# A change to a kernel

A Trainium2 kernel in raw Bass. Each change is traced through the code before it is run; then its result is given, and at the end why.

## The inputs

From the reference program:

~~~python
kernel_name = 'mk_recurrent_d2_jaxref_r8_782e93'
~~~

The reference program's inputs, by name, type and shape:

~~~text
L0_attn_x: float32 [8, 512, 128]
L0_attn_Wq: float32 [128, 128]
L0_attn_bq: float32 [128]
L0_attn_Wk: float32 [128, 128]
L0_attn_bk: float32 [128]
L0_attn_Wv: float32 [128, 128]
L0_attn_bv: float32 [128]
L0_attn_Wf: float32 [128, 128]
L0_attn_bf: float32 [128]
L0_ffn_centroids: float32 [64, 128]
L0_ffn_expert_biases: float32 [64]
L0_ffn_Ws_up: float32 [128, 64]
L0_ffn_Ws_down: float32 [64, 128]
L0_ffn_W_up: float32 [64, 128, 64]
L0_ffn_W_down: float32 [64, 64, 128]
L1_attn_W: float32 [512, 128]
L1_attn_b: float32 [512]
L1_attn_ln_w: float32 [128]
L1_attn_ln_b: float32 [128]
L1_ffn_router_w: float32 [8, 128]
L1_ffn_w1: float32 [8, 128, 512]
L1_ffn_w2: float32 [8, 512, 128]
~~~

## The kernel

This version passes the check below. Parts that the changes do not touch are left out, as marked.

~~~python
import numpy as np
import concourse.bass as bass
from concourse import mybir
from contextlib import ExitStack
ALU = mybir.AluOpType
ACT = mybir.ActivationFunctionType
AX = mybir.AxisListType
F32 = mybir.dt.float32
BF16 = mybir.dt.bfloat16
I32 = mybir.dt.int32
F16 = mybir.dt.float16
P = 128
D = 128
BATCH, SEQ = 8, 512
NTOK = BATCH * SEQ
TOK = 512
TILES = TOK // P
PASSES = BATCH // 2
# ... lines 19 to 22 left out
SCALE = 8.0
LN_EPS = 1e-5
E0, K0 = 64, 8
E1, K1 = 8, 2
CAPACITY = int(1.25 * NTOK * K1 / E1) + 1
UNITS = 32
CT = 11
CR = -(-CAPACITY // CT)
PLACES = CT * CR
REC = D + 2 * E1
NOWHERE = 1 << 20
WS = 64.0
QS = 16.0
# ... lines 36 to 52 left out
    def first(self):
        return isinstance(self.i, int) and self.i == 0 and self.p == 0
# ... lines 55 to 60 left out
def passes(eng, body):
    body(0)
    with eng.Fori(1, PASSES - 1) as i:
        body(i)
    body(PASSES - 1)
def apart(eng):
    eng.nop(nofuse=True)
UPC = (1, 4)
# ... lines 69 to 75 stand in the diff
LAG = 4
CHUNK = 8
JOBS = 2 * UNITS // CHUNK
YS = WS * WS
RAWS = 4
class Ahead:
    def __init__(self, nc, ctx):
        def sb(name, shape, dt=F32):
            return ctx.enter_context(nc.sbuf_tensor("p_" + name, shape, dt))
        def sem(name):
            return ctx.enter_context(nc.semaphore("p_" + name))
        self.gates = sb("gates", [P, SLOTS * GROUP, TOK])
# ... lines 88 to 91 left out
        self.sT = sb("sT", [P, TOK])
# ... lines 93 to 97 left out
        self.gate_in = [sem(f"gate_in{k}") for k in range(SLOTS)]
# ... lines 99 to 108 left out
def chunk(j):
    layer = int(j > JOBS)
    k = j - layer * (JOBS + 1)
    return layer, k % 2, slice(k // 2 * CHUNK, k // 2 * CHUNK + CHUNK), k % RAWS, (layer * JOBS + k) // RAWS + 1
def load_chunk(sp, io, pre, j):
    layer, side, units, k, _ = chunk(j)
    src = io[("up", "down")[side] + str(layer)]
    sp.dma_start(pre.raw[:, k], src[:, units, :]).then_inc(pre.raw_in[k], 16)
# ... lines 117 to 124 left out
def split_weights(dve, pre, j):
    def lift(j, side, layer, src, part):
        high, low = ((pre.wuh, pre.wul), (pre.wdh, pre.wdl))[side]
        dve.tensor_scalar(high[layer][part], src, WS, None, ALU.mult).then_inc(pre.wsplit, 1)
# ... lines 129 to 136 left out
    layer, side, units, k, order = chunk(j)
    dve.wait_ge(pre.raw_in[k], 16 * order)
    lift(j + layer, side, layer, pre.raw[:, k], (slice(None), units, slice(None)))
def attention_phase(nc, io, scratch, ident, consts_ready, pre):
    with ExitStack() as ctx:
        def sb(name, shape, dt=F32):
            return ctx.enter_context(nc.sbuf_tensor(name, shape, dt))
        def sem(name):
            return ctx.enter_context(nc.semaphore(name))
# ... lines 146 to 156 left out
        stats = sb("a_stats", [P, TILES, 6])
        meanvar = sb("a_meanvar", [P, TILES, 2])
        rstd = sb("a_rstd", [P, TILES, 1])
        vareps = sb("a_vareps", [P, TILES, 1])
        cvareps = sb("a_cvareps", [P, 1])
        neghalf = sb("a_neghalf", [P, TILES])
        xnT = sb("a_xnT", [P, TOK])
# ... lines 164 to 184 left out
        cmv = sb("a_cmv", [P, 2])
        crstd = sb("a_crstd", [P, 1])
        cn = sb("a_cn", [P, D])
        cT = sb("a_cT", [P, TOK])
        sT, s_out = pre.sT, pre.s_out
# ... lines 190 to 207 left out
        ln_eps, c_eps = sem("a_ln_eps"), sem("a_c_eps")
        ln_stats, ln_aggr, ln_rstd = sem("a_ln_stats"), sem("a_ln_aggr"), sem("a_ln_rstd")
        xn_ready = sem("a_xn_ready")
        misc_full, misc_free = sem("a_misc_full"), sem("a_misc_free")
        first_part, split, xsplit = sem("a_first_part"), sem("a_split"), sem("a_xsplit")
        x_out = sem("a_x_out")
# ... lines 214 to 229 left out
        c_stats, c_aggr, c_rstd, cn_done = (sem(f"a_c_{n}") for n in ("stats", "aggr", "rstd", "norm"))
# ... lines 231 to 253 left out
        def slot(s, tau, kt):
# ... lines 255 to 271 left out
        def period(f):
            def body(i):
                for p in range(2):
                    for tau in range(TILES):
                        f(Stage(i, p), tau)
# ... lines 277 to 299 left out
        def _(sp):
# ... lines 301 to 401 left out
            def step(s, tau):
                n, m = s.next(), s.after_next()
                more, further = not s.last(), not s.ending()
# ... lines 405 to 438 left out
        def _(pool):
# ... lines 440 to 517 left out
            def step(s, tau):
                n, m, more, further = s.next(), s.after_next(), not s.last(), not s.ending()
# ... lines 520 to 544 left out
        def _(act):
# ... lines 546 to 588 left out
            def step(s, tau):
                for kt in range(KT):
                    for g in range(NG):
# ... lines 592 to 594 left out
                        act.activation(probs[:, kt % 2, g, :], score[:, g % 2, :], ACT.Exp,
                                       scale=SCALE / (QS * QS)
# ... lines 597 to 719 left out
        def _(dve):
# ... lines 721 to 809 left out
            def bias_rows():
# ... lines 811 to 823 left out
                for a in range(3):
                    r = slice(32 * a, 32 * a + 1)
                    for side in range(2):
                        dve.tensor_scalar(brows[r, side], bpart[a][r, side].unsqueeze(1).broadcast_to([1, TILES, D]),
                                          1.0, None, ALU.mult).then_inc(b_parts, 1)
            def scaled_weights():
                dve.wait_ge(qk_w_in, 32)
                for side, w in enumerate((wq, wk)):
                    dve.tensor_scalar(wscaled[side][:], w[:], QS, None, ALU.mult).then_inc(w_scaled, 1)
# ... lines 833 to 853 left out
            def step(s, tau):
                n, m, more, further = s.next(), s.after_next(), not s.last(), not s.ending()
# ... lines 856 to 891 left out
                        split_weights(dve, pre, (tau - 2) * KT + kt)
            passes(dve, period(step))
            split_weights(dve, pre, JOBS)
            last = Stage(PASSES - 1, 1)
# ... lines 896 to 908 stand in the diff
DVE_USES = [u for u in USES[0] if u in DVE_USES]
ACT_USES = [u for u in USES[0] if u in ACT_USES]
POOL_AT = {"rstd": 8, "crstd": 25}
SENT_AT = (27, 29, 31)
SENT_LATER = (1, 3, 5, 7, 9)
SENDS = len(SENT_AT) + len(SENT_LATER)
PER = {"unit": NQ, "gate": (2 * 16 * GROUPS // SLOTS, 0), "once": (1, 0), "prep": (1, 0),
       "st_in": (32, 0), "ep_in": (32, 0), "m_full": (len(USES[0]), 0), "x_out": (16, 0),
       "act_rel": (len(ACT_USES), 0), "dve_rel": (len(DVE_USES), 0), "dma": (16, 0),
       "tiles": (TILES, 0), "logits": (1, 0), "sent": (16 * SENDS, 0)}
class Turn(Stage):
    def __init__(self, layer, i, p):
        Stage.__init__(self, i, p)
        self.layer = layer
    def n(self, counter, k):
        return self.layer * BATCH * PER[counter][0] + self.at(PER[counter][self.layer], k)
    def half(self, counter, k):
        return self.layer * PASSES * PER[counter][0] + self.own(PER[counter][self.layer], k)
    def first(self):
        return self.layer == 0 and Stage.first(self)
# ... lines 929 to 932 left out
            return Turn(0, self.i, 1)
        return None if self.ending() else Turn(0, self.i + 1, 0)
    def after_next(self):
        return None if self.ending() else Turn(0, self.i + 1, self.p)
# ... lines 937 to 950 stand in the diff
            for q in range(NQ[0]):
                if unit:
                    unit(s, q)
                if not s.first():
# ... lines 955 to 965 stand in the diff
        def sb(name, shape, dt=F32):
            return ctx.enter_context(nc.sbuf_tensor("m_" + name, shape, dt))
        def sem(name):
            return ctx.enter_context(nc.semaphore("m_" + name))
        wuh, wul, wdh, wdl = pre.wuh, pre.wul, pre.wdh, pre.wdl
        xh, xl = [pre.xh, sb("xh1", [P, TOK], F16)], [pre.xl, sb("xl1", [P, TOK], F16)]
        gates, gate_in = pre.gates, pre.gate_in
        sT = [sb(f"sT{p}", [P, TOK]) for p in range(2)]
# ... lines 974 to 980 stand in the diff
        neghalf = sb("neghalf", [P, TILES, 1])
        stats, mv = sb("stats", [P, TILES, 6]), sb("mv", [P, TILES, 2])
        cstats, cmv = sb("cstats", [P, TILES, 6]), sb("cmv", [P, TILES, 2])
        vareps, rstd, cvareps, crstd = (sb(n, [P, TILES, 1]) for n in ("vareps", "rstd", "cvareps", "crstd"))
        rec = [sb(f"rec{p}", [P, TILES, REC]) for p in range(2)]
# ... lines 986 to 1000 stand in the diff
        hps = ctx.enter_context(nc.psum_tensor("m_h", [P, max(HBANKS), 512], F32))
        yps = ctx.enter_context(nc.psum_tensor("m_y", [P, 512], F32))
        mps = ctx.enter_context(nc.psum_tensor("m_m", [P, NBANKS + 1, 512], F32))
        def cell_of(first, width):
            return mps[:, ROUTER, TILES * first:TILES * (first + width)].rearrange("p (t e) -> p t e", t=TILES)
        lg, both = cell_of(0, E1), cell_of(E1, E1)
        equal, rated = ([cell_of(E1 * (2 + 2 * k + j), E1) for j in range(K1)] for k in range(2))
        others = sb("others", grid)[:]
        picks = sb("picks", [P, K1, TILES, E1])
        chosen = [picks[:, k] for k in range(K1)]
        weighed = [cell_of(7 * E1, E1), sb("weighed1", grid)[:]]
        best = [sb("best0", [P, TILES, 1])[:], cell_of(8 * E1, 1)]
        share = [cell_of((8 + k) * E1 + 1, 1) for k in range(K1)]
# ... lines 1014 to 1026 stand in the diff
        lg_full = sem("lg_full")
        ln_stats, ln_aggr, ln_eps, ln_rstd = (sem("ln_" + n) for n in ("stats", "aggr", "eps", "rstd"))
        xn_ready, xn_out = sem("xn_ready"), sem("xn_out")
        placing, sent = sem("placing"), [sem(f"sent{p}") for p in range(2)]
        gate_lin, scan_done = sem("gate_lin"), sem("scan_done")
        z_done, h_done = sem("z_done"), sem("h_done")
        c_stats, c_aggr, c_eps, c_rstd = (sem("c_" + n) for n in ("stats", "aggr", "eps", "rstd"))
# ... lines 1034 to 1040 stand in the diff
        PER.update(top=(TOPS, 0), shares=(SHARES, 0), counting=(COUNTS, 0), placing=(PLACING, 0))
        def bank(b, name):
            return mps[:, USES[b.layer].index(name) % NBANKS, :]
        JOB_AT = {(0, 0, 0, 8): 0, (0, 0, 0, 16): 1, (0, 0, 0, 24): 2, (0, 0, 1, 12): 3, (0, 1, 0, 12): 4,
                  (0, 1, 1, 12): 5, (0, 2, 0, 12): 6, (0, 2, 1, 12): 7}
        def job_at(s, q):
            return JOB_AT.get((s.layer, s.i, s.p, q)) if isinstance(s.i, int) else None
        block = ctx.enter_context(nc.Block())
        @block.sync
        def _(sp):
# ... lines 1051 to 1053 left out
            def load_ep(s):
                sp.dma_start(sT[s.p][:], scratch["s0"][:, s.tokens()]).then_inc(ep_in[s.p], 16)
                x_t = io["x"].rearrange("(n p) d -> p n d", p=P)
                sp.dma_start(xres[s.p][:], x_t[:, s.tiles(), :]).then_inc(ep_in[s.p], 16)
# ... lines 1058 to 1064 left out
            def unit(s, q):
                if q < UNITS and q % GROUP == GROUP - 1:
                    g = q // GROUP + SLOTS
                    to = s if g < GROUPS else s.following()
                    if to:
                        sp.wait_ge(mul_done, s.n("unit", q + 1))
# ... lines 1071 to 1073 left out
                if k is not None and k + RAWS < JOBS:
                    sp.wait_ge(wsplit, 2 * (JOBS + 1 + k) + 4)
                    load_chunk(sp, io, pre, JOBS + 1 + k + RAWS)
            def follow(b, q):
                nxt = b.after_next()
                if q == 0 and nxt:
# ... lines 1080 to 1088 stand in the diff
                        load_ep(nxt)
                if q == 12:
                    sp.wait_ge(xn_ready, b.n("tiles", TILES))
                    apart(sp)
                    out_t = scratch["xn1"].rearrange("(n p) d -> p n d", p=P)
                    sp.dma_start(out_t[:, b.tiles(), :], rec[b.p][:, :, 0:D]).then_inc(xn_out, 16)
                if q == 32:
                    sp.wait_ge(act_rel, b.n("act_rel", ACT_USES.index("sR") + 1))
# ... lines 1097 to 1103 stand in the diff
            sp.wait_ge(xn_out, 16 * BATCH)
            sp.wait_ge(s_out, 16 * BATCH)
            for p in range(2):
                sp.wait_ge(sent[p], 16 * SENDS * PASSES)
        @block.gpsimd
        def _(pool):
            pool.memset(ones[:], 1.0).then_inc(cst, 1)
            pool.memset(earlier[:], 1.0).then_inc(cst, 1)
            pool.iota(token[:], [[P, NTOK // P]], base=0, channel_multiplier=1,
                      allow_small_or_imprecise_dtypes=True).then_inc(cst, 1)
            pool.wait_ge(cst, 2)
            pool.affine_select(out=earlier[:], in_=earlier[:], compare_op=ALU.is_ge, fill=0.0, base=-1,
# ... lines 1116 to 1126 stand in the diff
                    apart(pool)
                t, k = j // K1, j % K1
                to = bass.IndirectOffsetOnAxis(slot[b.p][:, TILES * k + t:TILES * k + t + 1], 0)
                pool.indirect_dma_start(scratch["slots"], to, rec[b.p][:, t, :], None,
                                        bounds_check=E1 * PLACES - 1, oob_is_err=False).then_inc(sent[b.p], 16)
            def further(b, q):
                if q in SENT_LATER:
                    send(b, len(SENT_AT) + SENT_LATER.index(q))
            def follow(b, q):
                if q in SENT_AT:
# ... lines 1137 to 1145 stand in the diff
            run_stages(pool, unit, follow, further=further)
            for q in range(NQ[0]):
                follow(LAST, q)
                further(LAST.back(), q)
            for q in SENT_LATER:
                further(LAST, q)
        @block.scalar
        def _(act):
            def high_part(s, q):
                k, r, r0 = s.place(q), RING[s.layer], rows(q)
# ... lines 1156 to 1162 stand in the diff
                h = hps[0:rows(q), k % HBANKS[s.layer], :]
                act.activation(h, h, ACT.Silu, scale=1.0 / WS).then_inc(silu_done, 1)
                if q:
                    high_part(s, q - 1)
                elif not s.first():
                    b = s.back()
                    high_part(b, NQ[b.layer] - 1)
            def follow(b, q):
# ... lines 1171 to 1179 stand in the diff
                        if not b.first():
                            act.wait_ge(shared_out, b.n("shares", 0))
                        act.activation(tgap[:], gap[:], ACT.Tanh, scale=0.5).then_inc(tgap_done, 1)
                        continue
                    act.wait_ge(m_full, b.n("m_full", USES[0].index(name) + 1))
                    src = bank(b, name)
                    if name == "xnT":
# ... lines 1187 to 1199 stand in the diff
                                           ).then_inc(act_rel, 1)
                    elif name == "sR":
                        if not b.first():
                            act.wait_ge(s_out, b.n("dma", 0))
                        act.activation(srow[:].rearrange("p t d -> p (t d)"), src, ACT.Copy).then_inc(act_rel, 1)
                    elif name == "nT":
                        act.activation(src, src, ACT.Tanh, scale=lnw[:], bias=lnb[:]).then_inc(h_done, 1)
            act.wait_ge(w_in, 16 * W_LOADS)
            act.activation(bgh[:, 0:3], bg[:, 0:3], ACT.Copy, scale=0.5).then_inc(bias_done, 1)
            act.activation(bgh[:, 3:4], bg[:, 3:4], ACT.Copy).then_inc(bias_done, 1)
            act.wait_ge(bias_done, 2)
            run_stages(act, unit, follow)
            high_part(LAST, NQ[0] - 1)
            for q in range(NQ[0]):
                follow(LAST, q)
        @block.tensor
# ... lines 1216 to 1222 stand in the diff
                    pe.wait_ge(wsplit, 2 * JOBS + 4)
                if q == 0 and not s.first():
                    pe.wait_ge(g_done, s.n("once", 0))
                pe.matmul(yps[:], wdh[n][0:r0, q, :], hidh[0:r0, r, :], start=(q == 0), stop=False)
                pe.matmul(yps[:], wdl[n][0:r0, q, :], hidh[0:r0, r, :], start=False, stop=False)
                pe.matmul(yps[:], wdh[n][0:r0, q, :], hidl[0:r0, r, :], start=False, stop=(q == NQ[n] - 1)
                          ).then_inc(dn_done, 1)
            def unit(s, q):
                n, k = s.layer, s.place(q) % HBANKS[s.layer]
                if q == 0:
                    pe.wait_ge(st_in[s.p], s.half("st_in", 32))
                if s.first() and q < UNITS and q % CHUNK == 0:
# ... lines 1235 to 1243 stand in the diff
                pe.matmul(dst, low, xh[s.p][:], start=False, stop=True).then_inc(up_done, 1)
                if q >= LAG:
                    down(s, q - LAG)
                elif not s.first():
                    b = s.back()
                    down(b, NQ[b.layer] - LAG + q)
            def bank_free(b, name):
                order = USES[0]
                k = order.index(name)
                same = [j for j in range(len(order)) if j % NBANKS == k % NBANKS]
                prev = k < NBANKS
# ... lines 1255 to 1261 stand in the diff
            def follow(b, q):
                if q == PE_AT["logits"]:
                    pe.wait_ge(act_rel, b.n("act_rel", ACT_USES.index("xnT") + 1))
                    if not b.first():
                        pe.wait_ge(dve_rel, b.n("dve_rel", 0))
                    for t in range(TILES):
                        op = pe.matmul(lg[:, t, :], xnT[:, t * P:t * P + P], rw[:], start=True, stop=True)
                    op.then_inc(lg_full, 1)
                for name in [u for u in USES[b.layer] if PE_AT[u] == q]:
                    dst = bank(b, name)
                    bank_free(b, name)
                    if name == "prodT":
                        pe.wait_ge(prod_done, b.n("once", 1))
                        for t in range(TILES):
                            op = pe.transpose(dst[:, t * P:t * P + P], prod[:, t * P:t * P + P], ident[:])
                    elif name == "xnT":
                        pe.wait_ge(xn_ready, b.n("tiles", TILES))
# ... lines 1279 to 1282 left out
                    elif name == "rank":
                        pe.wait_ge(shared_out, b.n("shares", SHARES))
# ... lines 1285 to 1293 left out
                    elif name == "cT":
                        pe.wait_ge(scan_done, b.n("prep", 1))
                        for t in range(TILES):
                            op = pe.transpose(dst[:, t * P:t * P + P], cell[:, t * P:t * P + P], ident[:])
                    elif name == "sR":
                        pe.wait_ge(dve_rel, b.n("dve_rel", DVE_USES.index("nT") + 1))
                        for t in range(TILES):
                            op = pe.transpose(dst[:, t * P:t * P + P], s1[:, t * P:t * P + P], ident[:])
                    elif name == "nT":
                        pe.wait_ge(dve_rel, b.n("dve_rel", DVE_USES.index("cT") + 1))
# ... lines 1304 to 1309 left out
            for k in range(LAG):
                down(LAST, NQ[0] - LAG + k)
            for q in range(NQ[0]):
                follow(LAST, q)
        @block.vector
        def _(dve):
            def unit(s, q):
                k, r, r0 = s.place(q), RING[s.layer], rows(q)
                dve.wait_ge(silu_done, s.n("unit", q + 1))
# ... lines 1319 to 1335 stand in the diff
                for name in steps_at(DVE_AT, q):
                    if name == "prod":
                        dve.wait_ge(g_done, b.n("once", 1))
# ... lines 1339 to 1383 stand in the diff
                        if not b.first():
                            dve.wait_ge(m_full, b.n("m_full", 0))
# ... lines 1386 to 1395 stand in the diff
                        if not b.first():
                            dve.wait_ge(c_rstd, b.n("prep", 0))
                        apart(dve)
                        for t in range(TILES):
                            dve.bn_stats(cstats[:, t, :], bank(b, "cT")[:, t * P:t * P + P]).then_inc(c_stats, 1)
                    elif name == "caggr":
                        dve.wait_ge(c_stats, b.n("tiles", TILES))
# ... lines 1403 to 1410 stand in the diff
                            dve.wait_ge(m_full, b.n("m_full", 0))
                        for t in range(TILES):
                            op = dve.tensor_scalar(cn[:, t, :], bank(b, "cT")[:, t * P:t * P + P], cmv[:, t, 0:1],
                                                   crstd[:, t, :], ALU.subtract, ALU.mult)
                        op.then_inc(dve_rel, 1)
                    elif name in ("top0", "top1"):
                        k = int(name[-1])
                        n = 6 * k
                        src = others if k else lg
                        if k:
                            dve.wait_ge(top, b.n("top", 6))
                        else:
                            dve.wait_ge(lg_full, b.n("logits", 1))
                        dve.tensor_reduce(best[k], src, AX.X, ALU.max).then_inc(top, 1)
                        dve.wait_ge(top, b.n("top", n + 1))
                        dve.tensor_tensor(equal[k], src, wide(best[k]), ALU.is_equal).then_inc(top, 1)
                        dve.wait_ge(top, b.n("top", n + 2))
                        dve.tensor_tensor(rated[k], equal[k], priority[:].broadcast_to(grid), ALU.mult
                                          ).then_inc(top, 1)
                        dve.wait_ge(top, b.n("top", n + 3))
                        dve.tensor_reduce(prior[k], rated[k], AX.X, ALU.max).then_inc(top, 1)
                        dve.wait_ge(top, b.n("top", n + 4))
# ... lines 1433 to 1438 stand in the diff
                        else:
                            dve.wait_ge(top, b.n("top", 5))
                            dve.scalar_tensor_tensor(others, chosen[0], -3.0e38, lg, ALU.mult, ALU.add
                                                     ).then_inc(top, 1)
                    elif name == "share":
                        dve.wait_ge(tgap_done, b.n("prep", 1))
                        for k, sign in enumerate((0.5, -0.5)):
                            dve.tensor_scalar(share[k], tgap[:], sign / YS, 0.5 / YS, ALU.mult, ALU.add
                                              ).then_inc(shared_out, 1)
                        for k in range(K1):
                            dve.wait_ge(shared_out, b.n("shares", 1 + 2 * k))
                            dve.tensor_tensor(weighed[k], chosen[k], wide(share[k]), ALU.mult
                                              ).then_inc(shared_out, 1)
                        dve.wait_ge(shared_out, b.n("shares", 4))
# ... lines 1453 to 1468 stand in the diff
                        dve.wait_ge(dve_rel, b.n("dve_rel", DVE_USES.index("rank") + 1))
                        dve.tensor_tensor(placed, ranked.unsqueeze(1).broadcast_to([P, K1, TILES, E1]), picks[:], ALU.mult
                                          ).then_inc(counting, 1)
                        dve.wait_ge(counting, b.n("counting", 1))
                        dve.tensor_reduce(place[:], placed, AX.X, ALU.add).then_inc(placing, 1)
# ... lines 1474 to 1480 stand in the diff
                        dve.wait_ge(counting, b.n("counting", 2))
                        dve.tensor_tensor(taken[:], taken[:], both[:, 0:1, :], ALU.add).then_inc(counting, 1)
            dve.memset(neghalf[:], -0.5).then_inc(dcst, 1)
            dve.memset(taken[:], 0.0).then_inc(dcst, 1)
            for e in range(E1):
# ... lines 1486 to 1492 stand in the diff
NB = len(BLOCKS)
FC = UPC[1]
ALL = E1 * NB
XLAG = 3
XBANKS = 4
XRING = 5
XBUFS = 3
PIECES = NTOK // (TILES * P)
PBUFS = 4
def expert_phase(nc, io, scratch, ident, pre):
    with ExitStack() as ctx:
        def sb(name, shape, dt=F32):
            return ctx.enter_context(nc.sbuf_tensor("e_" + name, shape, dt))
        def sem(name):
            return ctx.enter_context(nc.semaphore("e_" + name))
        def ps(name, shape):
            return ctx.enter_context(nc.psum_tensor("e_" + name, shape, F32))
# ... lines 1510 to 1512 left out
        hidh, hidl = sb("hidh", [P, XRING, 512], F16), sb("hidl", [P, XRING, 512], F16)
        yT = [sb(f"yT{k}", [P, 512]) for k in range(2)]
        yrow = [sb(f"yrow{k}", [CR, n, D]) for k, (_, n) in enumerate(BLOCKS)]
        kept = {n: sb(n, [P, PIECES, TILES * D]) for n in ("x1", "s1", "xn1")}
# ... lines 1517 to 1519 left out
        hps, yps = ps("h", [P, XBANKS, 512]), ps("y", [P, 2, 512])
# ... lines 1521 to 1523 left out
        up_done, silu_done, hi_done, lo_done, dn_done = (sem(n + "_done") for n in ("up", "silu", "hi", "lo", "dn"))
# ... lines 1525 to 1528 left out
        base_done, sum_full, g_done, scaled_done, added = (sem(n) for n in ("base", "sum", "g", "scaled", "added"))
# ... lines 1530 to 1540 left out
        def _(sp):
# ... lines 1542 to 1555 left out
            for b in range(NB):
                sp.wait_ge(put[b], put_by(b, E1))
# ... lines 1558 to 1591 left out
        def _(act):
# ... lines 1593 to 1622 left out
            for n in range(PIECES):
                act.wait_ge(sum_full, n + 1)
                bank = hps[:, n % XBANKS, :]
                act.activation(bank, bank, ACT.Silu).then_inc(g_done, 1)
        @block.tensor
        def _(pe):
# ... lines 1629 to 1678 left out
            for n in range(PIECES):
# ... lines 1680 to 1683 left out
                bank = hps[:, n % XBANKS, :]
# ... lines 1685 to 1688 left out
        def _(dve):
# ... lines 1690 to 1695 left out
            def result_rows(B):
# ... lines 1697 to 1700 left out
                share = rows_in[e % XBUFS][:, t0:t0 + nt, D + e:D + e + 1]
# ... lines 1702 to 1717 left out
            for n in range(PIECES):
# ... lines 1719 to 1721 left out
                bank = hps[:, n % XBANKS, :]
                dve.tensor_tensor(scaled[n % 2], bank, kept["s1"][:, n, :], ALU.mult).then_inc(scaled_done, 1)
# ... lines 1724 to 1726 left out
                dve.scalar_tensor_tensor(done[n % PBUFS], scaled[n % 2], 0.5, kept["x1"][:, n, :], ALU.mult, ALU.add
                                         ).then_inc(added, 1)
def build_program(nc, io):
    def dram(name, shape, dt=F32):
        return nc.dram_tensor("t_" + name, shape, dt, kind="Internal").ap()
# ... lines 1732 to 1754 left out
def kernel(**inputs):
# ... lines 1756 to 1778 left out
    io = {k: nc.dram_tensor(k, v.shape, mybir.dt.from_np(v.dtype), kind="ExternalInput").ap()
          for k, v in arrays.items()}
    io["out"] = nc.dram_tensor("out", [NTOK, D], F32, kind="ExternalOutput").ap()
# ... lines 1782 to 1784 left out
~~~

## The check

Each version is built for the chip and then run in the instruction-level simulator with its race detector on. The run must end, and the outputs must be finite and agree with the reference within bounds. A version can fail by a data race, a semaphore race, a deadlock, NaN or inf, wrong values, a read of memory that it has not written, or a refusal by the build. The simulator fills memory that was never written with NaN and refuses most reads of bytes that still belong to an earlier tile. The race detector takes semaphore waits and drains, with what follows from them, as order. Queue order serves between TensorE's matmuls and transposes, except in the row-tile case below; on another engine it does not order a compute instruction's write after an earlier compute instruction's read, whatever the distance. It also counts as data races, when nothing orders them, two engines on one PSUM bank and 32-partition quadrant, reads included; two matmuls from different row tiles of one tiling mode into one bank and quadrant; and two Pool instructions in which different Q7 cores both read or both write the same 16 partitions, the cores being counted from each operand's start partition. A wait on an engine's compute instruction covers its earlier compute instructions. Most reads of SBUF or PSUM bytes last written under another tensor's name are refused, padding included.

## Change 1, to the kernel above

~~~diff
--- before.py
+++ after.py
@@ -69,7 +69,7 @@
 GROUP = 2
 GROUPS = UNITS // GROUP
 SLOTS = E1 // GROUP
-HBANKS = (3, 4)
+HBANKS = (4, 4)
 NQ = (UNITS + 1, UNITS)
 SHARED = D // 2
 RING = (6, 8)
@@ -896,13 +896,14 @@
             for work in (context, denominators, context_stats, context_meanvar, context_vareps):
                 work(last, TILES - 1)
 USES = (["prodT", "xnT", "f", "i", "z", "o", "rank", "cT", "nT", "sR"], [])
-DVE_USES = ["prodT", "z", "rank", "cT", "nT"]
-ACT_USES = [u for u in USES[0] if u not in DVE_USES]
+DVE_USES = ["rank", "cT", "nT"]
+HELD = ["prodT", "f", "z"]
+ACT_USES = [u for u in USES[0] if u not in DVE_USES + HELD]
 NBANKS = 2
 ROUTER = NBANKS
 PE_AT = {"prodT": 6, "xnT": 13, "logits": 14, "f": 15, "i": 16, "z": 17, "o": 18, "rank": 22, "cT": 23,
          "nT": 29, "sR": 32}
-ACT_AT = {"g": 3, "xnT": 13, "f": 15, "i": 16, "z": 17, "o": 18, "share": 19, "nT": 29, "sR": 32}
+ACT_AT = {"g": 3, "x1": 8, "xnT": 13, "f": 15, "i": 16, "z": 17, "o": 18, "share": 19, "nT": 29, "sR": 32}
 DVE_AT = {"prod": 4, "xadd": 6, "stats": 7, "norm": 10, "top0": 15, "lin_f": 16, "top1": 18,
           "iz": 19, "scan": 20, "share": 21, "slots": 24, "cstats": 24, "caggr": 25, "cnorm": 27, "s1": 30}
 USES = (sorted(USES[0], key=lambda u: (PE_AT[u], USES[0].index(u))), USES[1])
@@ -937,14 +938,19 @@
     def second(self):
         return Stage.first(Turn(0, self.i, 1 - self.p)) and self.p == 1
     def place(self, q):
-        return self.p * NQ[self.layer] + q
+        return (2 * self.i + self.p) * NQ[self.layer] + q
     def tiles(self):
         return bass.ds(self.i * (2 * TILES) + self.p * TILES, TILES)
 def rows(q):
     return P if q < UNITS else SHARED
 def steps_at(table, q):
     return [k for k, v in table.items() if v == q]
-def run_stages(eng, unit, follow, written_out=False, further=None):
+DVE_LOW = (4, 10, 16, 22, 28)
+def low_count(u):
+    stage, q = divmod(u, NQ[0])
+    on_dve = stage * len(DVE_LOW) + sum(k <= q for k in DVE_LOW)
+    return (u + 1 - on_dve, on_dve)
+def run_stages(eng, unit, follow, further=None):
     def body(i):
         for p in range(2):
             s = Turn(0, i, p)
@@ -955,11 +961,8 @@
                     follow(s.back(), q)
                     if further and not s.second():
                         further(s.back().back(), q)
-    if written_out:
-        for i in range(PASSES):
-            body(i)
-    else:
-        passes(eng, body)
+    for i in range(PASSES):
+        body(i)
 LAST = Turn(0, PASSES - 1, 1)
 def mixture_phase(nc, io, scratch, ident, pre):
     with ExitStack() as ctx:
@@ -974,7 +977,7 @@
         xres = [sb(f"xres{p}", [P, TILES, D]) for p in range(2)]
         hid = sb("hid", [P, RING[0], TOK])
         hidh, hidl = sb("hidh", [P, RING[0], TOK], F16), sb("hidl", [P, RING[0], TOK], F16)
-        gT, prod = sb("gT", [P, TOK]), sb("prod", [P, TOK])
+        prod = sb("prod", [P, TOK])
         xnew = sb("xnew", [P, TILES, D])
         wg, bg, bgh = pre.wg, pre.bg, sb("bgh", [P, 4])
         lnw, lnb, rw = pre.lnw, pre.lnb, pre.rw
@@ -986,15 +989,14 @@
         slot = [sb(f"slot{p}", [P, K1 * TILES], I32) for p in range(2)]
         token = sb("token", [P, NTOK // P, 1])
         xnT, srow = sb("xnT", [P, TOK]), sb("srow", [P, TILES, D])
-        tg = {g: sb("tanh_" + g, [P, TOK]) for g in "fio"}
+        tg = {g: sb("tanh_" + g, [P, TOK]) for g in "io"}
         gate_f = sb("gate_f", [P, TOK])
-        iz, cell, s1 = (sb(n, [P, TOK]) for n in ("iz", "cell", "s1"))
+        cell, s1 = (sb(n, [P, TOK]) for n in ("cell", "s1"))
         cn = sb("cn", [P, TILES, D])
         grid = [P, TILES, E1]
         priority = sb("priority", [P, 1, E1])
         gap, tgap = sb("gap", [P, TILES, 1]), sb("tgap", [P, TILES, 1])
         over, place = sb("over", grid), sb("place", [P, K1, TILES])
-        start_of = sb("start_of", [P, K1, TILES])
         selh = sb("selh", grid, BF16)
         taken = sb("taken", [P, 1, E1], BF16)
         ones, earlier = sb("ones", [P, P], BF16), sb("earlier", [P, P], BF16)
@@ -1014,13 +1016,17 @@
         priors = sb("priors", [P, K1, TILES, 1])
         prior = [priors[:, k] for k in range(K1)]
         ranked = cell_of(10 * E1, E1)
+        second = cell_of(6 * E1, E1)
+        start_of = mps[:, ROUTER, 14 * E1 * TILES:14 * E1 * TILES + K1 * TILES].rearrange("p (k t) -> p k t", k=K1)
         placed = mps[:, ROUTER, 12 * E1 * TILES:(12 + K1) * E1 * TILES].rearrange("p (k t e) -> p k t e", k=K1, t=TILES)
         w_in, wsplit = pre.w_in, pre.wsplit
         cst, dcst = sem("cst"), sem("dcst")
         st_in = [pre.st_in, sem("st_in")]
         ep_in = [sem(f"ep_in{p}") for p in range(2)]
         up_done, dn_done = sem("up_done"), sem("dn_done")
-        silu_done, mul_done, hi_done, lo_done = (sem(n + "_done") for n in ("silu", "mul", "hi", "lo"))
+        silu_done, mul_done, hi_done = (sem(n + "_done") for n in ("silu", "mul", "hi"))
+        lo_done = (sem("pool_lo_done"), sem("dve_lo_done"))
+        x_added, x_kept, f_done, iz_done = (sem(n) for n in ("x_added", "x_kept", "f_done", "iz_done"))
         g_done, prod_done, x_out = sem("g_done"), sem("prod_done"), sem("x_out")
         m_full = sem("m_full")
         act_rel, dve_rel = sem("act_rel"), sem("dve_rel")
@@ -1034,7 +1040,7 @@
         bias_done, s_out = sem("bias_done"), sem("s_out")
         top, tgap_done, shared_out, counting = (sem(n) for n in ("top", "tgap", "shares", "counting"))
         W_LOADS = 5
-        TOPS = 6 + 5 + 1
+        TOPS = 6 + 5 + 2
         PLACING = 5
         SHARES = 2 + 2 + 1 + 1
         COUNTS = 3
@@ -1080,9 +1086,8 @@
                     sp.wait_ge(up_done, b.n("unit", NQ[b.layer]))
                     apart(sp)
                     load(nxt)
-                if q == 7:
-                    sp.wait_ge(dve_rel, b.n("dve_rel", 1))
-                    apart(sp)
+                if q == 9:
+                    sp.wait_ge(x_kept, b.n("once", 1))
                     out_t = scratch["x1"].rearrange("(n p) d -> p n d", p=P)
                     sp.dma_start(out_t[:, b.tiles(), :], xnew[:]).then_inc(x_out, 16)
                     if nxt:
@@ -1097,7 +1102,7 @@
                     apart(sp)
                     out_t = scratch["s1"].rearrange("(n p) d -> p n d", p=P)
                     sp.dma_start(out_t[:, b.tiles(), :], srow[:]).then_inc(s_out, 16)
-            run_stages(sp, unit, follow, written_out=True)
+            run_stages(sp, unit, follow)
             for q in range(NQ[0]):
                 follow(LAST, q)
             sp.wait_ge(x_out, 16 * BATCH)
@@ -1116,11 +1121,13 @@
                                pattern=[[1, P]], channel_multiplier=-1).then_inc(cst, 1)
             def unit(s, q):
                 k, r, r0 = s.place(q), RING[s.layer], rows(q)
+                if q in DVE_LOW:
+                    return
                 pool.wait_ge(hi_done, s.n("unit", q + 1))
                 if not (s.first() and q < min(RING)):
                     pool.wait_ge(dn_done, s.n("unit", q - min(RING) + 1))
                 pool.tensor_tensor(hidl[0:r0, k % r, :], hid[0:r0, k % r, :], hidh[0:r0, k % r, :],
-                                   ALU.subtract).then_inc(lo_done, 1)
+                                   ALU.subtract).then_inc(lo_done[0], 1)
             def send(b, j):
                 if j == 0:
                     pool.wait_ge(placing, b.n("placing", PLACING))
@@ -1137,9 +1144,13 @@
                     send(b, SENT_AT.index(q))
                 for name in steps_at(POOL_AT, q):
                     if name == "rstd":
+                        pool.wait_ge(ln_aggr, b.n("tiles", TILES))
+                        pool.tensor_scalar(vareps[:], mv[:, :, 1:2], LN_EPS, None, ALU.add).then_inc(ln_eps, 1)
                         pool.wait_ge(ln_eps, b.n("prep", 1))
                         pool.tensor_tensor(rstd[:], vareps[:], neghalf[:], ALU.pow).then_inc(ln_rstd, 1)
                     elif name == "crstd":
+                        pool.wait_ge(c_aggr, b.n("tiles", TILES))
+                        pool.tensor_scalar(cvareps[:], cmv[:, :, 1:2], 4 * LN_EPS, None, ALU.add).then_inc(c_eps, 1)
                         pool.wait_ge(c_eps, b.n("prep", 1))
                         pool.tensor_tensor(crstd[:], cvareps[:], neghalf[:], ALU.pow).then_inc(c_rstd, 1)
             pool.wait_ge(dcst, 2 + E1)
@@ -1156,7 +1167,8 @@
                 act.wait_ge(mul_done, s.n("unit", q + 1))
                 if not (s.first() and q < min(RING)):
                     act.wait_ge(dn_done, s.n("unit", q - min(RING) + 1))
-                act.activation(hidh[0:r0, k % r, :], hid[0:r0, k % r, :], ACT.Copy).then_inc(hi_done, 1)
+                gated = hps[:, k % HBANKS[0], :] if q in DVE_LOW else hid[0:r0, k % r, :]
+                act.activation(hidh[0:r0, k % r, :], gated, ACT.Copy).then_inc(hi_done, 1)
             def unit(s, q):
                 k = s.place(q)
                 act.wait_ge(up_done, s.n("unit", q + 1))
@@ -1171,9 +1183,13 @@
                 for name in steps_at(ACT_AT, q):
                     if name == "g":
                         act.wait_ge(dn_done, b.n("unit", NQ[b.layer]))
+                        act.activation(bank(b, "xnT"), yps[:], ACT.Silu, scale=1.0 / YS).then_inc(g_done, 1)
+                        continue
+                    if name == "x1":
+                        act.wait_ge(ln_stats, b.n("tiles", TILES))
                         if not b.first():
-                            act.wait_ge(prod_done, b.n("once", 0))
-                        act.activation(gT[:], yps[:], ACT.Silu, scale=1.0 / YS).then_inc(g_done, 1)
+                            act.wait_ge(x_out, b.n("x_out", 0))
+                        act.activation(xnew[:].rearrange("p t d -> p (t d)"), bank(b, "prodT"), ACT.Copy).then_inc(x_kept, 1)
                         continue
                     if name == "share":
                         act.wait_ge(top, b.n("top", TOPS))
@@ -1187,13 +1203,13 @@
                         act.activation(xnT[:], src, ACT.Copy).then_inc(act_rel, 1)
                     elif name in "fizo":
                         w = "fioz".index(name)
-                        if not b.first():
-                            if name == "f":
-                                act.wait_ge(gate_lin, b.n("prep", 0))
-                            elif name in "io":
-                                reader = DVE_USES.index("z" if name == "i" else "nT") + 1
-                                act.wait_ge(dve_rel, b.n("dve_rel", reader - len(DVE_USES)))
-                        if name == "z":
+                        if not b.first() and name == "i":
+                            act.wait_ge(iz_done, b.n("once", 0))
+                        if not b.first() and name == "o":
+                            act.wait_ge(dve_rel, b.n("dve_rel", 0))
+                        if name == "f":
+                            act.activation(src, src, ACT.Tanh, scale=0.5, bias=bgh[:, w:w + 1]).then_inc(f_done, 1)
+                        elif name == "z":
                             act.activation(src, src, ACT.Tanh, bias=bgh[:, w:w + 1]).then_inc(z_done, 1)
                         else:
                             act.activation(tg[name][:], src, ACT.Tanh, scale=0.5, bias=bgh[:, w:w + 1]
@@ -1216,7 +1232,8 @@
         def _(pe):
             def down(s, q):
                 n, r, r0 = s.layer, s.place(q) % RING[s.layer], rows(q)
-                pe.wait_ge(lo_done, s.n("unit", q + 1))
+                on_dve = q in DVE_LOW
+                pe.wait_ge(lo_done[on_dve], low_count(s.place(q))[on_dve])
                 if s.first() and q < UNITS and q % CHUNK == 0:
                     pe.wait_ge(wsplit, 4 * (q // CHUNK) + 4)
                 if s.first() and q == UNITS:
@@ -1235,9 +1252,12 @@
                     pe.wait_ge(wsplit, 4 * (q // CHUNK) + 2)
                 if s.first() and q == UNITS:
                     pe.wait_ge(wsplit, 2 * JOBS + 4)
-                ring = HBANKS[n]
-                if not (s.first() and q < ring):
-                    pe.wait_ge(mul_done, s.n("unit", q - ring + 1))
+                if not (s.first() and q < HBANKS[n]):
+                    old = s.place(q) - HBANKS[n]
+                    if old % NQ[0] in DVE_LOW:
+                        pe.wait_ge(lo_done[1], low_count(old)[1])
+                    else:
+                        pe.wait_ge(mul_done, old + 1)
                 dst, high, low = hps[0:rows(q), k, :], wuh[n][:, q, 0:rows(q)], wul[n][:, q, 0:rows(q)]
                 pe.matmul(dst, high, xh[s.p][:], start=True, stop=False)
                 pe.matmul(dst, high, xl[s.p][:], start=False, stop=False)
@@ -1255,7 +1275,10 @@
                 old = order[same[-1] if prev else k - NBANKS]
                 if prev and b.first():
                     return
-                if old in ACT_USES:
+                if old in HELD:
+                    reader = {"prodT": (xn_ready, "tiles", TILES), "f": (gate_lin, "prep", 1), "z": (scan_done, "prep", 1)}
+                    pe.wait_ge(reader[old][0], b.n(reader[old][1], reader[old][2]))
+                elif old in ACT_USES:
                     pe.wait_ge(act_rel, b.n("act_rel", ACT_USES.index(old) + 1 - prev * len(ACT_USES)))
                 else:
                     pe.wait_ge(dve_rel, b.n("dve_rel", DVE_USES.index(old) + 1 - prev * len(DVE_USES)))
@@ -1319,17 +1342,27 @@
                 if q < UNITS and q % (GROUP * UPC[s.layer]) == 0:
                     g = q // (GROUP * UPC[s.layer])
                     dve.wait_ge(gate_in[g % SLOTS], s.n("gate", 16 * 2 * (g // SLOTS + 1)))
-                if not (s.first() and q < min(RING)):
-                    dve.wait_ge(lo_done, s.n("unit", q - min(RING) + 1))
+                if k >= RING[0] and (k - RING[0]) % NQ[0] not in DVE_LOW:
+                    dve.wait_ge(lo_done[0], low_count(k - RING[0])[0])
                 if q < UNITS:
-                    dve.tensor_tensor(hid[:, k % r, :], hps[:, k % HBANKS[s.layer], :], gates[:, (q // UPC[s.layer]) % (SLOTS * GROUP), :],
-                                      ALU.mult).then_inc(mul_done, 1)
+                    h = hps[:, k % HBANKS[0], :]
+                    gated = h if q in DVE_LOW else hid[:, k % r, :]
+                    dve.tensor_tensor(gated, h, gates[:, q % (SLOTS * GROUP), :], ALU.mult).then_inc(mul_done, 1)
                 else:
                     dve.tensor_scalar(hid[0:r0, k % r, :], hps[0:r0, k % HBANKS[s.layer], :], WS, None, ALU.mult
                                       ).then_inc(mul_done, 1)
+                if q - 1 in DVE_LOW:
+                    low_part(s, q - 1)
                 k = job_at(s, q)
                 if k is not None:
                     split_weights(dve, pre, JOBS + 1 + k)
+            def low_part(s, q):
+                k = s.place(q)
+                dve.wait_ge(hi_done, s.n("unit", q + 1))
+                if k >= RING[0]:
+                    dve.wait_ge(dn_done, k - RING[0] + 1)
+                dve.tensor_tensor(hidl[:, k % RING[0], :], hps[:, k % HBANKS[0], :], hidh[:, k % RING[0], :],
+                                  ALU.subtract).then_inc(lo_done[1], 1)
             def wide(t):
                 return t.broadcast_to(grid)
             def follow(b, q):
@@ -1339,45 +1372,41 @@
                         dve.wait_ge(ep_in[b.p], b.half("ep_in", 32))
                         if not b.first():
                             dve.wait_ge(m_full, b.n("m_full", 1 - PER["m_full"][0]))
-                        dve.tensor_tensor(prod[:], gT[:], sT[b.p][:], ALU.mult).then_inc(prod_done, 1)
+                        dve.tensor_tensor(prod[:], bank(b, "xnT"), sT[b.p][:], ALU.mult).then_inc(prod_done, 1)
                     elif name == "xadd":
                         dve.wait_ge(m_full, b.n("m_full", 1))
-                        if not b.first():
-                            dve.wait_ge(x_out, b.n("x_out", 0))
-                        dve.tensor_tensor(xnew[:].rearrange("p t d -> p (t d)"),
-                                          xres[b.p][:].rearrange("p t d -> p (t d)"), bank(b, "prodT"), ALU.add
-                                          ).then_inc(dve_rel, 1)
+                        dve.tensor_tensor(bank(b, "prodT"), xres[b.p][:].rearrange("p t d -> p (t d)"), bank(b, "prodT"),
+                                          ALU.add).then_inc(x_added, 1)
                     elif name == "stats":
-                        dve.wait_ge(dve_rel, b.n("dve_rel", 1))
+                        dve.wait_ge(x_added, b.n("once", 1))
                         if not b.first():
                             dve.wait_ge(ln_rstd, b.n("prep", 0))
                         apart(dve)
                         for t in range(TILES):
-                            dve.bn_stats(stats[:, t, :], xnew[:, t, :]).then_inc(ln_stats, 1)
+                            dve.bn_stats(stats[:, t, :], bank(b, "prodT")[:, t * P:t * P + P]).then_inc(ln_stats, 1)
                         dve.wait_ge(ln_stats, b.n("tiles", TILES))
                         apart(dve)
                         for t in range(TILES):
                             dve.bn_aggr(mv[:, t, :], stats[:, t, :]).then_inc(ln_aggr, 1)
-                        dve.wait_ge(ln_aggr, b.n("tiles", TILES))
-                        dve.tensor_scalar(vareps[:], mv[:, :, 1:2], LN_EPS, None, ALU.add).then_inc(ln_eps, 1)
                     elif name == "norm":
                         dve.wait_ge(ln_rstd, b.n("prep", 1))
+                        dve.wait_ge(x_kept, b.n("once", 1))
                         if not b.first():
                             dve.wait_ge(m_full, b.n("m_full", 2 - len(USES[0])))
                             dve.wait_ge(xn_out, b.n("dma", 0))
                         if not (b.first() or b.second()):
                             dve.wait_ge(sent[b.p], b.half("sent", 0))
                         for t in range(TILES):
-                            dve.tensor_scalar(rec[b.p][:, t, 0:D], xnew[:, t, :], mv[:, t, 0:1], rstd[:, t, :],
+                            dve.tensor_scalar(rec[b.p][:, t, 0:D], bank(b, "prodT")[:, t * P:t * P + P], mv[:, t, 0:1], rstd[:, t, :],
                                               ALU.subtract, ALU.mult).then_inc(xn_ready, 1)
                     elif name == "lin_f":
-                        dve.wait_ge(act_rel, b.n("act_rel", ACT_USES.index("f") + 1))
-                        dve.tensor_scalar(gate_f[:], tg["f"][:], 0.5, 0.5, ALU.mult, ALU.add).then_inc(gate_lin, 1)
+                        dve.wait_ge(f_done, b.n("once", 1))
+                        dve.tensor_scalar(gate_f[:], bank(b, "f"), 0.5, 0.5, ALU.mult, ALU.add).then_inc(gate_lin, 1)
                     elif name == "iz":
                         dve.wait_ge(act_rel, b.n("act_rel", ACT_USES.index("i") + 1))
                         dve.wait_ge(z_done, b.n("prep", 1))
-                        dve.scalar_tensor_tensor(iz[:], tg["i"][:], 1.0, bank(b, "z"), ALU.add, ALU.mult
-                                                 ).then_inc(dve_rel, 1)
+                        dve.scalar_tensor_tensor(bank(b, "z"), tg["i"][:], 1.0, bank(b, "z"), ALU.add, ALU.mult
+                                                 ).then_inc(iz_done, 1)
                     elif name == "s1":
                         dve.wait_ge(act_rel, b.n("act_rel", ACT_USES.index("o") + 1))
                         dve.wait_ge(h_done, b.n("prep", 1))
@@ -1386,10 +1415,11 @@
                         dve.scalar_tensor_tensor(s1[:], tg["o"][:], 1.0, bank(b, "nT"), ALU.add, ALU.mult
                                                  ).then_inc(dve_rel, 1)
                     elif name == "scan":
-                        dve.wait_ge(dve_rel, b.n("dve_rel", DVE_USES.index("z") + 1))
+                        dve.wait_ge(iz_done, b.n("once", 1))
+                        dve.wait_ge(gate_lin, b.n("prep", 1))
                         if not b.first():
                             dve.wait_ge(m_full, b.n("m_full", USES[0].index("cT") + 1 - len(USES[0])))
-                        dve.tensor_tensor_scan(cell[:], gate_f[:], iz[:], 0.0, ALU.mult, ALU.add
+                        dve.tensor_tensor_scan(cell[:], gate_f[:], bank(b, "z"), 0.0, ALU.mult, ALU.add
                                                ).then_inc(scan_done, 1)
                     elif name == "cstats":
                         dve.wait_ge(m_full, b.n("m_full", USES[0].index("cT") + 1))
@@ -1403,8 +1433,6 @@
                         apart(dve)
                         for t in range(TILES):
                             dve.bn_aggr(cmv[:, t, :], cstats[:, t, :]).then_inc(c_aggr, 1)
-                        dve.wait_ge(c_aggr, b.n("tiles", TILES))
-                        dve.tensor_scalar(cvareps[:], cmv[:, :, 1:2], 4 * LN_EPS, None, ALU.add).then_inc(c_eps, 1)
                     elif name == "cnorm":
                         dve.wait_ge(c_rstd, b.n("prep", 1))
                         if not b.first():
@@ -1433,6 +1461,7 @@
                         dve.tensor_tensor(chosen[k], rated[k], wide(prior[k]), ALU.is_equal
                                           ).then_inc(top, 1)
                         if k:
+                            dve.tensor_tensor(second, rated[k], wide(prior[k]), ALU.is_equal).then_inc(top, 1)
                             if not b.first():
                                 dve.wait_ge(tgap_done, b.n("prep", 0))
                             dve.tensor_tensor(gap[:], best[0], best[1], ALU.subtract).then_inc(top, 1)
@@ -1453,16 +1482,16 @@
                         dve.tensor_tensor(rec[b.p][:, :, D:D + E1], weighed[0], weighed[1], ALU.add).then_inc(shared_out, 1)
                         if not b.first():
                             dve.wait_ge(m_full, b.n("m_full", USES[0].index("rank") + 1 - len(USES[0])))
-                        dve.tensor_tensor(selh[:], chosen[0], chosen[1], ALU.add).then_inc(shared_out, 1)
+                        dve.tensor_tensor(selh[:], chosen[0], second, ALU.add).then_inc(shared_out, 1)
                     elif name == "slots":
                         dve.wait_ge(m_full, b.n("m_full", USES[0].index("rank") + 1))
                         ranks = bank(b, "rank")[:, 0:TILES * E1].rearrange("p (t e) -> p t e", e=E1)
                         dve.tensor_scalar(over[:], ranks, float(CAPACITY), float(NOWHERE), ALU.is_ge, ALU.mult
                                           ).then_inc(placing, 1)
-                        dve.scalar_tensor_tensor(rec[b.p][:, :, D + E1:].bitcast(I32), chosen[1], float(NTOK),
+                        dve.scalar_tensor_tensor(rec[b.p][:, :, D + E1:].bitcast(I32), second, float(NTOK),
                                                  token[:, TILES * (2 * b.i + b.p):TILES * (2 * b.i + b.p + 1), :]
                                                  .broadcast_to(grid), ALU.mult, ALU.add).then_inc(placing, 1)
-                        dve.tensor_scalar(start_of[:], priors[:].rearrange("p k t o -> p k (t o)"), -float(PLACES),
+                        dve.tensor_scalar(start_of, priors[:].rearrange("p k t o -> p k (t o)"), -float(PLACES),
                                           float(E1 * PLACES), ALU.mult, ALU.add).then_inc(placing, 1)
                         dve.wait_ge(placing, b.n("placing", 1))
                         dve.tensor_tensor(ranked, ranks, over[:], ALU.add).then_inc(dve_rel, 1)
@@ -1474,7 +1503,7 @@
                         dve.wait_ge(placing, b.n("placing", 4))
                         if not (b.first() or b.second()):
                             dve.wait_ge(sent[b.p], b.half("sent", 0))
-                        dve.tensor_tensor(slot[b.p][:].rearrange("p (k t) -> p k t", k=K1), place[:], start_of[:], ALU.add
+                        dve.tensor_tensor(slot[b.p][:].rearrange("p (k t) -> p k t", k=K1), place[:], start_of, ALU.add
                                           ).then_inc(placing, 1)
                         dve.tensor_reduce(both[:, 0:1, :].rearrange("p o e -> p e o"), selh[:].rearrange("p t e -> p e t"),
                                           AX.X, ALU.add).then_inc(counting, 1)
@@ -1486,7 +1515,7 @@
                 dve.memset(priority[:, :, e:e + 1], float(E1 - e)).then_inc(dcst, 1)
             dve.wait_ge(dcst, 2 + E1)
             dve.wait_ge(cst, 4)
-            run_stages(dve, unit, follow, written_out=True)
+            run_stages(dve, unit, follow)
             for q in range(NQ[0]):
                 follow(LAST, q)
 BLOCKS = ((0, 4), (4, 4), (8, 3))
~~~

### Trace

1. Hunks, in order.
- `HBANKS` (3,4) to (4,4).
- `DVE_USES` shrinks, `HELD` appears, and `ACT_AT` gains `x1` at 8.
- `place` becomes absolute, `DVE_LOW` and `low_count` are new, and every engine's stages are written out.
- SBUF tensors `gT`, `tanh_f`, `iz` and `start_of` go; `second` and `start_of` become router cells.
- `lo_done` becomes a pair, and `x_added`, `x_kept`, `f_done`, `iz_done` are new; `TOPS` is 13.
- SP stores `xnew` at q 9 after `x_kept`.
- Pool skips the `DVE_LOW` units and computes `vareps` and `cvareps`.
- ACT reads `hps` for low units, writes g into bank `xnT`, copies `xnew`, and does tanh f in place.
- PE: new waits for `down`, the hps ring and `bank_free`.
- DVE: gating in PSUM, `low_part`, and in-place xadd, iz and scan operands.

2. Space. `hps` is shaped by `max(HBANKS)`, already 4. With `yps` 1 and `mps` 3 that is 8 banks, as before. SBUF only shrinks. Five semaphores are added; the full count is not printed.

3. Router cells, in columns of 512: lg 0–31, both 32–63, equal 64–127, rated 128–191. `second` is 4·48=192 to 223. weighed0 follows at 224, best1 at 256, shares at 260 and 292, ranked 320–351, placed 384–447. `start_of` takes 448–455. No overlap.

4. hps ring. A 66-unit period is 2 mod 4, so the old periodic index would break; `(2 * self.i + self.p) * NQ` gives place 33 for stage 1 q 0, bank 1, old unit 29. Unit 29 is not low, so PE waits `mul_done` 30. At q 8 of stage 0, old is 4: `low_count(4)` is (4,1), so `lo_done[1]`≥1. Last stage q 32: place 263, old 259, q 28 of stage 7, so on_dve=40=8·5. The counts agree with one `lo_done[1]` increment per low unit.

5. Does anyone touch a low unit's bank unordered? DVE multiplies in place after `silu_done`; ACT reads `gated` after `mul_done`; `low_part` reads after `hi_done`; PE rewrites after `lo_done[1]`. One chain, reads included.

6. Can `low_part` stall the ring? For q 4, DVE issues mul(5), then waits hi(4). ACT issues silu(5), then high(4). PE reaches unit 5 needing only bank 1 from unit 1. PE first needs unit 4's bank at unit 8, where it also runs down(4). The `dn_done` wait of unit 10 names unit 4, finished by PE unit 8. No cycle.

7. `hid`, `hidh`, `hidl` reuse. DVE writing `hid` for k waits `lo_done[0]` of k-6 unless that unit is low. Low k-6 with non-low k occurs at q 1 of the next stage: slots of 28, 22, 16, 10, 4 held nothing in `hid`. The last use is q 31 a stage earlier, long covered by other `lo_done[0]` waits. `hidl` writers both wait for `dn_done` of k-6. ACT rewrites `hidh` after the same `dn_done`, and that down had waited for the low part, hence DVE's or Pool's read.

8. Bank numbers: prodT 0, xnT 1, f 0, i 1, z 0, o 1, rank 0, cT 1, nT 0, sR 1. Is `activation(bank(b, "xnT"), yps[:]` ordered after ACT's own read of sR of the previous stage? Queue order does not serve. ACT issues the sR copy in `follow(b-1, 32)`, then `high_part(b, 32)` in the next stage's unit 0. Pool's low part waits that `hi_done`, PE's down(b,32) waits Pool, and g waits `dn_done` for all 33. Since a wait covers ACT's earlier instructions, the sR copy is finished. At the tail, `high_part(LAST, 32)` precedes `follow(LAST, 3)` too.

9. DVE reads g for prod after `g_done`. PE overwrites bank 1 with xnT only after `xn_ready`, whose DVE instructions follow prod. That also closes the first stage, where `bank_free` returns early.

10. Bank 0, first half. xadd rewrites prodT after `m_full`; stats wait `x_added`; ACT's x1 waits all four `ln_stats`, so no ACT read meets a DVE read of the bank. Norm waits `x_kept`. PE's f waits `xn_ready` for four tiles. `xnew` reuse waits `x_out`, 16 per stage. SP's DMA, and the reload of `sT` and `xres`, wait `x_kept`, which stands after prod and xadd by `ln_stats`. The dropped `apart(sp)` is a nop; the wait still precedes the DMAs in SP's stream.

11. Bank 0, second half. f: ACT in place, `f_done`, DVE `lin_f`, `gate_lin`; PE's z waits `gate_lin`. z: `z_done`, iz in place, `iz_done`, scan, `scan_done`; PE's rank waits `scan_done`. nT waits `dve_rel` for rank, and the next prodT waits for nT. `tg["i"]` is reused after `iz_done`; `tg["o"]` after all three `dve_rel` of the earlier stage. DVE issues rank (24), cT (27), nT (30), matching sorted `DVE_USES`. `ACT_USES` is xnT, i, o, sR, and each still increments `act_rel`.

12. Operand legality. The PSUM page allows VectorE one PSUM tensor input. xadd takes `xres` and a bank; iz and scan pair SBUF with bank z; prod pairs bank xnT with `sT`; `low_part` pairs `hps` with `hidh`; selh is `chosen[0]` with `second`; slot is `place` with `start_of`. All single, and the PSUM outputs are fp32. Pool's new instructions touch only SBUF.

13. Pool's `vareps`. It waits `ln_aggr` of this stage; DVE's stats had waited the previous `ln_rstd`, so the earlier read is closed. Norm reads `mv` on DVE after `ln_rstd`, which is after `ln_aggr`. The crstd path has the same shape through `c_aggr` and `c_rstd`.

14. TOPS by count: top0 gives 6; top1 gives reduce 7, equal 8, rated 9, prior 10, chosen 11, second 12, gap 13. ACT waits 13, so `tgap_done` carries `second` to selh on DVE. The `placing` wait for 4 covers `start_of` at 3. Next stage's logits wait `dve_rel` to nT, issued after every router access of slots.

15. Cross-engine waits in follow. ACT at 8 waits DVE at 7, which needs PE 6, DVE 4, ACT 3 and PE unit 3. Pool at 8 first needs hi(8), issued at ACT unit 9 after x1; DVE norm at 10 then waits Pool and ACT, and PE needs norm only at 13. PE at 17 waits DVE 16, which needs PE 14 and ACT 15; PE at 22 waits DVE 20 and 21. Every edge points backward.

16. Values: the gated product stays fp32 in PSUM, and every formula is unchanged. The forecast is a pass. The riskiest access is g written into bank 1 over ACT's earlier sR read, closed by `act.wait_ge(dn_done, b.n("unit", NQ[b.layer]))` through hi, lo and dn. What remains open is in lines left out.

Verdict before the run: it passes the check (chance of passing: 80 in 100).

### Result

The version passed the check. It also gave the right result on a Trainium2 chip.

## Why change 1 passed

A near version failed with a data race:

~~~text
PsumBankConflict: PSUM bank conflict (core 0): DVE READ(m_m) and the earlier Activation READ(m_m) both use PSUM bank 5, partitions 0-31, and nothing orders them: the earlier instruction is Activation instruction #687 and engine DVE is only synchronized with Activation instructions through #685.
Prior Instruction I-8571 : ACT Activation wait:S[m_x_added]>=1 out=[dt.float32@m_xnew_set:[[512, 128], [1, 512]]] in=[dt.float32@m_m_set:[[1536, 128], [1, 512]], 0, 1, 0] func=ActivationFunctionType.Copy  update:S[m_x_kept]++1
Current Instruction I-12612 : DVE BNStats out=[dt.float32@m_stats_set:[[24, 128], [1, 6]]] in=[dt.float32@m_m_set:[[1536, 128], [1, 128]]]  update:S[m_ln_stats]++1
~~~

From that version to this one:

~~~diff
--- before.py
+++ after.py
@@ -904,5 +904,5 @@
 PE_AT = {"prodT": 6, "xnT": 13, "logits": 14, "f": 15, "i": 16, "z": 17, "o": 18, "rank": 22, "cT": 23,
          "nT": 29, "sR": 32}
-ACT_AT = {"g": 3, "x1": 7, "xnT": 13, "f": 15, "i": 16, "z": 17, "o": 18, "share": 19, "nT": 29, "sR": 32}
+ACT_AT = {"g": 3, "x1": 8, "xnT": 13, "f": 15, "i": 16, "z": 17, "o": 18, "share": 19, "nT": 29, "sR": 32}
 DVE_AT = {"prod": 4, "xadd": 6, "stats": 7, "norm": 10, "top0": 15, "lin_f": 16, "top1": 18,
           "iz": 19, "scan": 20, "share": 21, "slots": 24, "cstats": 24, "caggr": 25, "cnorm": 27, "s1": 30}
@@ -1087,5 +1087,5 @@
                     apart(sp)
                     load(nxt)
-                if q == 7:
+                if q == 9:
                     sp.wait_ge(x_kept, b.n("once", 1))
                     out_t = scratch["x1"].rearrange("(n p) d -> p n d", p=P)
@@ -1187,5 +1187,5 @@
                         continue
                     if name == "x1":
-                        act.wait_ge(x_added, b.n("once", 1))
+                        act.wait_ge(ln_stats, b.n("tiles", TILES))
                         if not b.first():
                             act.wait_ge(x_out, b.n("x_out", 0))
~~~

The place that could most easily break is bank `prodT`, which after this change two engines read. `xadd` leaves its sum in PSUM, DVE's `bn_stats` reads it, ACT copies it to `xnew`, and DVE's `norm` reads it again. Two lines keep ACT's read between the DVE reads: `act.wait_ge(ln_stats, b.n("tiles", TILES))` before the copy, and `dve.wait_ge(x_kept, b.n("once", 1))` before `norm`.

Of DVE's work in this stage, the near version's ACT waited only for `x_added`, as the message shows: `wait:S[m_x_added]>=1` on the Copy that updates `m_x_kept`. DVE's `BNStats`, which updates `m_ln_stats`, needed the same `x_added`, so nothing ordered the two reads. The message names the pair, I-8571 and I-12612, both reading `m_m` in bank 5. With `hps` at four banks and `yps` at one, bank 5 is the first of `mps`, where `prodT` lives.

The deciding rule is in the check and in the message: two engines on one PSUM bank and 32-partition quadrant need an order, reads included. The Trainium skill's PSUM page agrees, reporting that a ScalarE read with a VectorE read raised `PSUM_COLLISION` on trn2. No run of the near version on a chip is shown. The moves of `x1` to 8 and of the store to 9 are likely placement only.

The trace in hindsight. Step 10 decided it: it names the `ln_stats` wait and then `x_kept` before `norm`, the pair that the near version lacked in part. Step 16 ranked the `g` write as riskier, but its closure through hi, lo and dn holds.

Two claims are too wide.
- Step 6, "needing only bank 1 from unit 1": PE first issues `down(s, q - LAG)` in unit 4, which waits for unit 0's low part. That part follows ACT unit 1, so no cycle forms.
- Step 15, "Every edge points backward": `xadd` at 6 waits for `prodT` issued by PE at 6, and Pool's `crstd` at 25 waits for `caggr` at 25. These are same-index edges, and harmless. The wait that the step itself names, Pool at 8 for hi(8) from ACT unit 9, points to a later index; it closes no cycle, since ACT unit 9 does not wait for Pool at 8.

The pass settles the unprinted semaphore total of step 2 and the left-out lines of step 16.

To carry over. When a value that one engine consumed from SBUF is kept in PSUM and a second engine also reads it there, check that semaphores order every pair of reads by different engines on that bank and quadrant, not only the write before them.
